# A change to a kernel

A Trainium2 kernel in raw Bass. Each change is traced through the code before it is run; then its result is given, and at the end why.

## The inputs

From the reference program:

~~~python
kernel_name = 'mk_flamingo_gated_d2_seqx_r8_1cfba3'
~~~

The reference program's inputs, by name, type and shape:

~~~text
x: float32 [8, 128, 128]
ctx_1024: float32 [8, 77, 128]
mask_BxSxS2_bk1: bool [8, 128, 77]
g_xattn: float32 [2]
g_ffn: float32 [2]
L0_xattn_W_merge: float32 [128, 128]
L0_xattn_b_merge: float32 [128]
L0_ffn_dw_kernel: float32 [128, 1, 3]
L0_ffn_dw_bias: float32 [128]
L0_ffn_pw_w: float32 [128, 128]
L0_ffn_pw_b: float32 [128]
L0_ffn_router_w: float32 [8, 128]
L0_ffn_router_b: float32 [8]
L0_ffn_expert_w: float32 [8, 128, 128]
L0_ffn_expert_b: float32 [8, 128]
L0_ffn_out_w: float32 [128, 128]
L0_ffn_out_b: float32 [128]
L0_ffn_norm_w: float32 [128]
L0_ffn_ff_down_w: float32 [32, 128]
L0_ffn_ff_down_b: float32 [32]
L0_ffn_ff_up_w: float32 [128, 32]
L0_ffn_ff_up_b: float32 [128]
L1_xattn_W_q: float32 [128, 128]
L1_xattn_b_q: float32 [128]
L1_xattn_W_k: float32 [128, 128]
L1_xattn_b_k: float32 [128]
L1_xattn_W_v: float32 [128, 128]
L1_xattn_b_v: float32 [128]
L1_ffn_router_w: float32 [64, 128]
L1_ffn_correction_bias: float32 [64]
L1_ffn_up_w: float32 [64, 128, 64]
L1_ffn_down_w: float32 [64, 64, 128]
L1_ffn_shared_up_w: float32 [128, 256]
L1_ffn_shared_down_w: float32 [256, 128]
~~~

## The kernel

This version passes the check below. Parts that the changes do not touch are left out, as marked.

~~~python
from contextlib import ExitStack
import concourse.bass as bass
from concourse import mybir
F32 = mybir.dt.float32
F32R = mybir.dt.float32r
U8 = mybir.dt.uint8
ALU = mybir.AluOpType
ACT = mybir.ActivationFunctionType
AX_X = mybir.AxisListType.X
P = 128
NEG_INF = -1e9
PAD = -3.0e38
PICKED = 3.0e38
IS_PICKED = 1.0e38
def columns(**widths):
    at, out = 0, {}
# ... lines 17 to 20 left out
def layout(D, E0, E1, HID, KD):
    cols = columns(merge_T=D, wk=D, wv=D, bk=1, pw_T=D, dwk=KD, dwb=1, pwb=1, r0_T=E0, outw_T=D,
                   ffd_T=HID, wq=D, bq=1, r1_T=E1)
    rows = columns(gates=4, b_merge=D, r0b=E0, out_b=D, norm_w=D, ff_up_b=D, b_v=D, r1b=E1)
    return cols, rows
def flamingo_kernel(nc, x, ctx_tok, ctx_T, mask, w_cols, w_rows, expert_T, expert_b, ff_up, up_w, down_w, out):
    L, B, D = x.shape
    LK = ctx_tok.shape[0]
    E0 = expert_b.shape[1] // D
    HID = ff_up.shape[0]
    E1, HI, SH = 64, 64, 256
    KD = 3
    (C, _), (R, NR) = layout(D, E0, E1, HID, KD)
    T = 4
    HALVES = B // T
    N = T * P
    G8 = 8
    EG = E1 // G8
    TOPG = 4
# ... lines 40 to 59 stand in the diff
                size *= n
            at = taken[arena.name]
            taken[arena.name] = at + size
            assert at + size <= arena.shape[1]
            ap = arena[0:shape[0], at:at + size]
# ... lines 65 to 78 stand in the diff
        eb_hi = sb("eb_hi", [2, E0 * P], F32R)
        eb2 = sb("eb2", [2, E0 * P], F32R)
        neg_row1 = sb("neg_row1", [2, 1])
        ones2f = sb("ones2f", [2, P])
        ones2 = sb("ones2", [2, P], F32R)
        r0_hi = sb("r0_hi", [P, E0], F32R)
# ... lines 85 to 91 stand in the diff
        tg = sb("tg", [P, 4])
        grows = sb("grows", [P, 3, P])
        neg_inf = sb("neg_inf", [P, T, LK])
        neg_half = sb("neg_half", [P, T])
        bn = halves("bn", [P, T, 6])
        mv = halves("mv", [P, T, 2])
        veps = halves("veps", [P, T])
        rstd = halves("rstd", [P, T])
        tok = halves("tok", [P, T, P])
        featT = halves("featT", [P, N])
        KT = halves("KT", [P, T * LK])
        V = halves("V", [LK, T, P])
        att = halves("att", [P, T, LK])
        mx = halves("mx", [P, T])
        nmx = halves("nmx", [P, T])
        total = halves("total", [P, T])
        rs = halves("rs", [P, T])
        G = halves("G", [LK, T, P])
        xb = halves("xb", [P, T, P])
        xr = halves("xr", [P, T, P])
        ucv = halves("ucv", [P, T, P + KD - 1])
        cv = halves("cv", [P, T, P])
        y_hi = [carve(early_r, [P, N]) for _ in range(HALVES)]
        y_lo = [carve(early_r, [P, N]) for _ in range(HALVES)]
        lv = halves("lv", [P, T, 16])
        top = halves("top", [P, T, 32])
# ... lines 118 to 125 stand in the diff
        sg = halves("sg", [P, T, E1])
        sfc = halves("sfc", [P, T, E1])
        g8 = halves("g8", [P, T, G8, 8])
        gv = halves("gv", [P, T, 16])
        gtop = halves("gtop", [P, T, 16])
# ... lines 131 to 148 stand in the diff
            return ap.rearrange("p (t n) -> p t n", t=T)
        per = {
            **{f"ln_var{n}": 1 for n in range(5)}, **{f"ln_rstd{n}": 1 for n in range(5)},
            "q_ready": 1, "q_T": 1, "qT_copied": 1, "kv_done": 1, "kv_copied": 2,
            "scores": 1, "max_ready": 1, "att_exp": 1, "att_ready": 1, "G_done": 1, "G_copied": 1,
            "Y_done": 1, "xb_ready": 1, "x1_ready": 1, "u_ready": 1, "u_T": 1, "conv_ready": 1, "pw_done": 1,
            "pw_silu": 1, "y_ready": 1, "y_rounded": 1, "y_split": 1, "logits0": 1, "lmid_ready": 1, "ltanh": 1,
            "ez_done": 2 * T, "ez_silu": 2 * T, "ew_ready": 2 * T, "rw_ready": 1, "tile_summed": T,
            "comb_T": 1, "comb_copied": 1, "hp_done": 1, "hp_ready": 1, "ssq_ready": 1, "h_ready": 1,
            "h_T": 1, "hT_copied": 1, "ffd_done": 1, "gelu_ready": 1, "ffu_done": 1, "x1b_ready": 1,
# ... lines 159 to 165 stand in the diff
        def sem(name):
            return ctx.enter_context(nc.semaphore(name))
        in_loaded, attn_w_loaded, ffn_w_loaded, expT_loaded = sem("in_loaded"), sem("attn_w_loaded"), sem("ffn_w_loaded"), sem("expT_loaded")
# ... lines 169 to 177 stand in the diff
            instruction.then_inc(sems[name], 1)
        STAGES = 21
        def run_stages(front):
            for k in range(STAGES):
# ... lines 182 to 195 stand in the diff
        def _(sp):
            sp.dma_start(x_in[:], x).then_inc(in_loaded, 16)
            sp.dma_start(W[:, 0:split_w], w_cols[:, 0:split_w]).then_inc(attn_w_loaded, 16)
# ... lines 199 to 205 stand in the diff
                sp.dma_start(out[:, p * T:(p + 1) * T, :], tok[p][:]).then_inc(stored, 16)
            sp.wait_ge(stored, 16 * HALVES)
        @block.gpsimd
        def _(pool):
            nc.gpsimd.memset(ident[:], 0.0).then_inc(pool_setup, 1)
            nc.gpsimd.memset(neg_row1[:], 0.0).then_inc(pool_setup, 1)
            nc.gpsimd.memset(neg_half[:], -0.5).then_inc(pool_setup, 1)
            pool.wait_ge(pool_setup, 3)
            nc.gpsimd.affine_select(out=ident[:], in_=ident[:], compare_op=ALU.not_equal, fill=1.0, base=0,
# ... lines 215 to 223 stand in the diff
            def add_row(dst, src, n, name):
                signal(nc.gpsimd.tensor_tensor(dst, src, grows[:, n:n + 1, :].broadcast_to([P, T, P]), ALU.add), name)
            def front(k, p):
                if k == 0:
                    power(0, p)
                    if p == 0:
                        for q in range(HALVES):
                            nc.gpsimd.memset(ucv[q][:, :, 0:KD - 1], 0.0).then_inc(consts_ready, 1)
                            for pad in (lv, top, gv, gtop):
                                nc.gpsimd.memset(pad[q][:], PAD).then_inc(consts_ready, 1)
                elif k == 2:
                    if p == 0:
                        pool.wait_ge(grows_ready, 1)
                        pool.wait_ge(in_loaded, 32)
                    add_row(xb[p][:], x_in[:, p * T:(p + 1) * T, :], 0, "xb_ready")
                elif k == 5:
                    power(1, p)
                elif k == 6:
                    wait(pool, "x1_ready", p)
                    add_row(xb[p][:], xr[p][:], 1, "x1b_ready")
                elif k == 9:
                    wait(pool, "rw_ready", p)
                    for c in range(2 * T):
                        t, half = divmod(c, 2)
                        wait(pool, "ez_silu", p, c + 1)
                        if p * T + t >= 2:
                            pool.wait_ge(sems["tile_summed"], p * T + t - 1)
                        signal(nc.gpsimd.tensor_tensor(
                            ew[:, t % 2, half * 512:(half + 1) * 512].rearrange("p (e o) -> p e o", o=P),
                            es[:, (p * 2 * T + c) % 3, :].rearrange("p (e o) -> p e o", o=P),
# ... lines 254 to 259 stand in the diff
                    wait(pool, "x2_ready", p)
                    add_row(xb[p][:], xr[p][:], 2, "x2b_ready")
# ... lines 262 to 276 stand in the diff
            act.dma_start(rows[:], w_rows.broadcast_to([P, NR])).then_inc(in_loaded, 16)
            act.dma_start(ctxT[:], ctx_T).then_inc(attn_w_loaded, 16)
            act.dma_start(mask_in[:], mask).then_inc(attn_w_loaded, 16)
            act.dma_start(expT[:], expert_T).then_inc(expT_loaded, 16)
            act.dma_start(eb[:], expert_b.broadcast_to([2, E0 * P])).then_inc(expT_loaded, 16)
            act.wait_ge(in_loaded, 32)
            nc.scalar.activation(tg[:], rows[:, R["gates"]], ACT.Tanh).then_inc(gates_ready, 1)
            def front(k, p):
                if k == 1:
                    wait(act, "kv_done", p)
                    signal(nc.scalar.activation(KT[p][:], F(p, 2)[:, 0:T * LK], ACT.Identity, bias=W[:, C["bk"]]), "kv_copied")
                    signal(nc.scalar.copy(V[p][:], tiles(F(p, 3)[0:LK, :])), "kv_copied")
                elif k == 2:
                    wait(act, "max_ready", p)
                    for t in range(T):
                        last = nc.scalar.activation(att[p][:, t, :], att[p][:, t, :], ACT.Exp, bias=nmx[p][:, t:t + 1],
                                                    accum_out=total[p][:, t:t + 1])
                    signal(last, "att_exp")
                elif k == 3:
                    wait(act, "G_done", p)
                    signal(nc.scalar.copy(G[p][:], tiles(F(p, 2)[0:LK, :])), "G_copied")
                    if p == 1:
                        act.wait_ge(expT_loaded, 32)
                        nc.scalar.copy(exp_hi[:], expT[:]).then_inc(exp_rounded, 1)
                        nc.scalar.copy(eb_hi[:], eb[:]).then_inc(exp_rounded, 1)
# ... lines 302 to 319 left out
                elif k == 11:
                    wait(act, "hp_ready", p)
                    for t in range(T):
                        last = nc.scalar.activation(sq[p][:, t, :], hp[p][:, t, :], ACT.Square, accum_out=total[p][:, t:t + 1])
# ... lines 324 to 330 left out
                elif k == 15:
                    wait(act, "q2_T", p)
                    signal(nc.scalar.copy(featT[p][:], F(p, 1)[:]), "q2T_copied")
                    wait(act, "QT_done", p)
                    signal(nc.scalar.activation(featT[p][:], F(p, 2)[:], ACT.Identity, bias=W[:, C["bq"]]), "QT_copied")
                elif k == 16:
                    wait(act, "max2_ready", p)
                    for t in range(T):
                        last = nc.scalar.activation(att[p][:, t, :], F(p, 0)[:, t * LK:(t + 1) * LK], ACT.Exp, bias=nmx[p][:, t:t + 1],
                                                    scale=SCALE, accum_out=total[p][:, t:t + 1])
                    signal(last, "exp2")
                elif k == 17:
                    wait(act, "P_T", p)
                    signal(nc.scalar.copy(G[p][:], tiles(F(p, 1)[0:LK, :])), "PT_copied")
                elif k == 18:
                    wait(act, "xf_T", p)
                    signal(nc.scalar.copy(x_hi[p][:], F(p, 1)[:]), "xf_rounded")
                elif k == 19:
                    wait(act, "logits1", p)
# ... lines 350 to 372 stand in the diff
            V_ = nc.vector
            chain = [0]
            def mark(instruction):
# ... lines 376 to 382 left out
            def variance(p, src, n):
                for t in range(T):
                    mark(V_.bn_stats(bn[p][:, t, :], src[:, t, :]))
# ... lines 386 to 390 left out
            def normalise(p, src, n, name):
                wait(dve, f"ln_rstd{n}", p)
                for t in range(T):
                    last = V_.tensor_scalar(tok[p][:, t, :], src[:, t, :], mv[p][:, t, 0:1], rstd[p][:, t:t + 1],
                                            ALU.subtract, ALU.mult)
                signal(last, name)
            def row(name):
                return rows[:, R[name]].unsqueeze(1).broadcast_to([P, T, P])
            def front(k, p):
                x_p = x_in[:, p * T:(p + 1) * T, :]
                if k == 0:
                    dve.wait_ge(in_loaded, 32)
                    variance(p, x_p, 0)
                    if p == 0:
                        dve.wait_ge(gates_ready, 1)
                        mark(V_.tensor_scalar(grows[:, 0, :], rows[:, R["b_merge"]], tg[:, 0:1], None, ALU.mult))
                        mark(V_.tensor_scalar(grows[:, 1, :], rows[:, R["ff_up_b"]], tg[:, 2:3], None, ALU.mult))
                        own()
                        V_.tensor_scalar(grows[:, 2, :], rows[:, R["b_v"]], tg[:, 1:2], None, ALU.mult).then_inc(grows_ready, 1)
                    normalise(p, x_p, 0, "q_ready")
                elif k == 1:
# ... lines 412 to 419 stand in the diff
                    wait(dve, "scores", p)
                    link(V_.tensor_scalar(att[p][:], tiles(F(p, 1)[:, 0:T * LK]), SCALE, None, ALU.mult))
                    link(V_.copy_predicated(att[p][:], mask_in[:, p * T:(p + 1) * T, :], neg_inf[:]))
                    link(V_.tensor_reduce(mx[p][:], att[p][:], AX_X, ALU.max))
                    signal(V_.tensor_scalar(nmx[p][:], mx[p][:], -1.0, None, ALU.mult), "max_ready")
                elif k == 3:
                    wait(dve, "att_exp", p)
                    link(V_.reciprocal(rs[p][:], total[p][:]))
                    signal(V_.tensor_tensor(att[p][:], att[p][:], rs[p][:].unsqueeze(2).broadcast_to([P, T, LK]), ALU.mult), "att_ready")
                elif k == 4:
                    wait(dve, "Y_done", p)
                    wait(dve, "xb_ready", p)
                    signal(V_.scalar_tensor_tensor(xr[p][:], tiles(F(p, 0)[:]), tg[:, 0:1], xb[p][:], ALU.mult, ALU.add), "x1_ready")
                    wait(dve, "x1_ready", p)
                    variance(p, xr[p], 1)
# ... lines 435 to 439 left out
                elif k == 5:
                    normalise(p, xr[p], 1, "u_ready")
                    if p == 1:
                        dve.wait_ge(exp_rounded, 2)
                        V_.tensor_tensor(exp_lo[:], expT[:], exp_hi[:].bitcast(F32), ALU.subtract).then_inc(exp_split, 1)
                        V_.scalar_tensor_tensor(eb2[:], eb_hi[:].bitcast(F32), neg_row1[:], eb[:],
                                                ALU.mult, ALU.add).then_inc(exp_split, 1)
# ... lines 447 to 484 left out
                elif k == 11:
# ... lines 486 to 488 left out
                    for t in range(T):
                        last = V_.scalar_tensor_tensor(hp[p][:, t, :], hp[p][:, t, :], rstd[p][:, t:t + 1], rows[:, R["norm_w"]],
# ... lines 491 to 501 left out
                elif k == 16:
                    wait(dve, "scores2", p)
                    link(V_.tensor_reduce(mx[p][:], tiles(F(p, 0)[:, 0:T * LK]), AX_X, ALU.max))
                    signal(V_.tensor_scalar(nmx[p][:], mx[p][:], -SCALE, None, ALU.mult), "max2_ready")
                elif k == 17:
                    wait(dve, "exp2", p)
                    link(V_.reciprocal(rs[p][:], total[p][:]))
                    link(V_.tensor_scalar(rs[p][:], rs[p][:], tg[:, 1:2], None, ALU.mult))
                    wait(dve, "H_done", p)
                    wait(dve, "x2b_ready", p)
                    for t in range(T):
                        mark(V_.scalar_tensor_tensor(xr[p][:, t, :], F(p, 2)[:, t * P:(t + 1) * P], rs[p][:, t:t + 1], xb[p][:, t, :],
                                                     ALU.mult, ALU.add))
                    own()
                    variance(p, xr[p], 4)
                elif k == 18:
# ... lines 518 to 531 stand in the diff
                for t in range(T):
                    for g in range(G8):
                        mark(V_.max(g8[p][:, t, g, :], sfc[p][:, t, g * EG:(g + 1) * EG]))
                own()
                link(V_.tensor_tensor(gv[p][:, :, 0:G8], g8[p][:, :, :, 0], g8[p][:, :, :, 1], ALU.add))
# ... lines 537 to 543 left out
                for t in range(T):
                    mark(V_.scalar_tensor_tensor(
                        sfc[p][:, t, :].rearrange("p (g e) -> p g e", g=G8),
                        gmr[p][:, t, 0:G8].unsqueeze(2).broadcast_to([P, G8, EG]), IS_PICKED,
                        sfc[p][:, t, :].rearrange("p (g e) -> p g e", g=G8), ALU.is_ge, ALU.mult))
                own()
                for t in range(T):
                    mark(V_.max(etop[p][:, t, :], sfc[p][:, t, :]))
                own()
                for t in range(T):
                    mark(V_.match_replace(sc[p][:, t, :], etop[p][:, t, :], sfc[p][:, t, :], PICKED))
                own()
                link(V_.scalar_tensor_tensor(sc[p][:], sc[p][:], IS_PICKED, sg[p][:], ALU.is_ge, ALU.mult))
                link(V_.tensor_reduce(total[p][:], sc[p][:], AX_X, ALU.add))
                link(V_.tensor_scalar(total[p][:], total[p][:], 1e-20, None, ALU.add))
# ... lines 559 to 608 stand in the diff
            def transposes(dst, src, rows_=P):
                for t in range(T):
                    last = nc.tensor.transpose(dst[0:rows_, t * P:(t + 1) * P], src[:, t, :], ident[:])
                return last
            def split3(dst, a, b, start=True, stop=True):
                mm(dst, a[0], b[0], start=start, stop=False)
                mm(dst, a[0], b[1], start=False, stop=False)
                return mm(dst, a[1], b[0], start=False, stop=stop)
            def front(k, p):
                if k == 0:
                    if p == 0:
                        pe.wait_ge(attn_w_loaded, 64)
                    kT = ctxT[:, p * T * LK:(p + 1) * T * LK]
                    mm(F(p, 2)[:, 0:T * LK], W[:, C["wk"]], kT, start=True, stop=True)
                    for t in range(T):
# ... lines 624 to 630 stand in the diff
                    wait(pe, "qT_copied", p)
                    for t in range(T):
                        n = p * T + t
                        last = mm(F(p, 1)[:, t * LK:(t + 1) * LK], featT[p][:, t * P:(t + 1) * P], ctxT[:, n * LK:(n + 1) * LK],
                                  start=True, stop=True)
                    signal(last, "scores")
                elif k == 3:
                    wait(pe, "att_ready", p)
                    wait(pe, "kv_copied", p)
                    for t in range(T):
                        last = mm(F(p, 2)[0:LK, t * P:(t + 1) * P], att[p][:, t, :], W[:, C["merge_T"]], start=True, stop=True)
                    signal(last, "G_done")
                elif k == 4:
                    wait(pe, "G_copied", p)
                    for t in range(T):
                        last = mm(F(p, 0)[:, t * P:(t + 1) * P], ctx_in[:, p * T + t, :], G[p][:, t, :], start=True, stop=True)
# ... lines 647 to 653 left out
                elif k == 7:
                    wait(pe, "y_split", p)
                    for t in range(T):
                        ts = slice(t * P, (t + 1) * P)
                        last = split3(F(p, 2)[:, t * E0:(t + 1) * E0], (y_hi[p][:, ts], y_lo[p][:, ts]), (r0_hi[:], r0_lo[:]))
                    signal(last, "logits0")
                elif k == 9:
                    if p == 0:
                        pe.wait_ge(exp_split, 2)
                    for c in range(2 * T):
                        t, half = divmod(c, 2)
                        ts, cols = slice(t * P, (t + 1) * P), slice(half * 512, (half + 1) * 512)
# ... lines 666 to 669 left out
                elif k == 10:
# ... lines 671 to 673 left out
                    for t in range(T):
                        ts = slice(t * P, (t + 1) * P)
                        mm(F(p, 0)[:, ts], featT[p][:, ts], W[:, C["outw_T"]], start=True, stop=False)
                        mm(F(p, 0)[:, ts], y_hi[p][:, ts], ident_r[:], start=False, stop=False)
                        last = mm(F(p, 0)[:, ts], y_lo[p][:, ts], ident_r[:], start=False, stop=True)
# ... lines 679 to 685 left out
                elif k == 13:
                    wait(pe, "gelu_ready", p)
                    for t in range(T):
                        last = mm(F(p, 0)[:, t * P:(t + 1) * P], gl[p][:, t * P:(t + 1) * P], ffu[:, 0:P], start=True, stop=True)
# ... lines 690 to 693 left out
                elif k == 15:
# ... lines 695 to 697 left out
                    for t in range(T):
                        last = mm(F(p, 0)[:, t * LK:(t + 1) * LK], featT[p][:, t * P:(t + 1) * P], KT[p][:, t * LK:(t + 1) * LK],
                                  start=True, stop=True)
                    signal(last, "scores2")
                elif k == 16:
                    wait(pe, "exp2", p)
                    signal(transposes(F(p, 1), att[p], LK), "P_T")
                elif k == 17:
                    wait(pe, "PT_copied", p)
                    for t in range(T):
                        last = mm(F(p, 2)[:, t * P:(t + 1) * P], G[p][:, t, :], V[p][:, t, :], start=True, stop=True)
                    signal(last, "H_done")
                elif k == 18:
                    wait(pe, "xf_ready", p)
                    signal(transposes(F(p, 1), tok[p]), "xf_T")
                elif k == 19:
                    wait(pe, "x_split", p)
                    for t in range(T):
# ... lines 716 to 774 stand in the diff
    import concourse.bacc as _bacc
    from concourse import mybir as _mybir
    from concourse.bass_utils import run_bass_kernel_spmd as _run
    g = {name: _np.asarray(value) for name, value in inputs.items()}
    D = g["x"].shape[2]
    E0, E1 = g["L0_ffn_expert_w"].shape[0], g["L1_ffn_up_w"].shape[0]
    HID, KD = g["L0_ffn_ff_down_w"].shape[0], g["L0_ffn_dw_kernel"].shape[2]
    (C, _), (R, _) = layout(D, E0, E1, HID, KD)
# ... lines 783 to 789 left out
    by_row = {
        "gates": _np.concatenate([g["g_xattn"], g["g_ffn"]]), "b_merge": g["L0_xattn_b_merge"],
# ... lines 792 to 794 left out
    HI = g["L1_ffn_up_w"].shape[2]
    B = g["x"].shape[0]
    arrays = {
        "x_tok": g["x"].transpose(1, 0, 2), "ctx_tok": g["ctx_1024"].transpose(1, 0, 2),
        "ctx_T": g["ctx_1024"].transpose(2, 0, 1).reshape(D, -1),
        "mask_tok": g["mask_BxSxS2_bk1"].transpose(1, 0, 2),
        "w_cols": _np.concatenate([by_col[name] for name in C], axis=1),
        "w_rows": _np.concatenate([by_row[name] for name in R])[None, :],
# ... lines 803 to 810 stand in the diff
    args = []
    for name in arrays:
        a = arrays[name] = _np.ascontiguousarray(arrays[name])
        args.append(nc.dram_tensor(name, a.shape, _mybir.dt.from_np(a.dtype), kind="ExternalInput").ap())
    out = nc.dram_tensor("out_tok", (g["x"].shape[1], B, D), _mybir.dt.float32, kind="ExternalOutput").ap()
    flamingo_kernel(nc, *args, out)
    r = _run(nc, [arrays], core_ids=[0])
    return _np.ascontiguousarray(r.results[0]["out_tok"].transpose(1, 0, 2))
~~~

## The check

Each version is built for the chip and then run in the instruction-level simulator with its race detector on. The run must end, and the outputs must be finite and agree with the reference within bounds. A version can fail by a data race, a semaphore race, a deadlock, NaN or inf, wrong values, a read of memory that it has not written, or a refusal by the build. The simulator fills memory that was never written with NaN and refuses most reads of bytes that still belong to an earlier tile.

## Change 1, to the kernel above

~~~diff
--- before.py
+++ after.py
@@ -40,20 +40,19 @@
     GW = 512
     EPG = GW // HI
     JB = GW // P
-    ROUTED = E1 * HI // GW
+    GROUPS = 1 + E1 * HI // GW
     SHARED_J = SH // P
-    U = B
+    U = HALVES * JB
     SCALE = float(D) ** -0.5
-    assert L == P and D == P and LK <= P and N == 512 and HALVES * JB == U
-    assert (ROUTED - 2) % 2 == 0
+    assert L == P and D == P and LK <= P and N == 512 and 2 * E1 == P
+    assert (GROUPS - 3) % 2 == 0
     with ExitStack() as ctx:
         def sb(name, shape, dt=F32):
             return ctx.enter_context(nc.sbuf_tensor(name, shape, dt))
         def halves(name, shape, dt=F32):
             return [sb(f"{name}{h}", shape, dt) for h in range(HALVES)]
-        early = sb("early", [P, 2 * U * GW])
         early_r = sb("early_r", [P, 8 * N], F32R)
-        taken = {"early": 0, "early_r": 0}
+        taken = {"early_r": 0}
         def carve(arena, shape):
             size = 1
             for n in shape[1:]:
@@ -65,14 +64,14 @@
             if len(shape) == 3:
                 ap = ap.rearrange("p (a b) -> p a b", b=shape[2])
             return ap
-        x_in = carve(early, [P, B, P])
-        ctx_in = carve(early, [LK, B, P])
-        ctxT = carve(early, [P, B * LK])
+        x_in = sb("x_in", [P, B, P])
+        ctx_in = sb("ctx_in", [LK, B, P])
+        ctxT = sb("ctxT", [P, B * LK])
         mask_in = sb("mask_in", [P, B, LK], U8)
         W = sb("W", [P, w_cols.shape[1]])
         rows = sb("rows", [P, NR])
         ffu = sb("ffu", [HID, P + 1])
-        expT = carve(early, [P, E0 * P])
+        expT = sb("expT", [P, E0 * P])
         exp_hi = carve(early_r, [P, E0 * P])
         exp_lo = carve(early_r, [P, E0 * P])
         eb = sb("eb", [2, E0 * P])
@@ -85,7 +84,7 @@
         r0_lo = sb("r0_lo", [P, E0], F32R)
         r1_hi = sb("r1_hi", [P, E1], F32R)
         r1_lo = sb("r1_lo", [P, E1], F32R)
-        up_sb = sb("up_sb", [P, (ROUTED + 1) * GW])
+        up_sb = sb("up_sb", [P, up_w.shape[1]])
         down_sb = sb("down_sb", [P, down_w.shape[1]])
         ident = sb("ident", [P, P])
         ident_r = sb("ident_r", [P, P], F32R)
@@ -118,8 +117,8 @@
         mr = halves("mr", [P, T, 16])
         mid = halves("mid", [P, T])
         rw = halves("rw", [P, T, E0])
-        es = carve(early, [P, 3, GW])
-        ew = carve(early, [P, 2, E0 * P])
+        es = sb("es", [P, 3, GW])
+        ew = sb("ew", [P, 2, E0 * P])
         hp = halves("hp", [P, T, P])
         sq = halves("sq", [P, T, P])
         gl = halves("gl", [HID, N])
@@ -131,18 +130,23 @@
         gmr = halves("gmr", [P, T, 16])
         etop = halves("etop", [P, T, 8])
         sc = halves("sc", [P, T, E1])
+        c_parts = halves("c_parts", [P, T, 2 * E1], F32R)
+        c_T = halves("c_T", [P, N], F32R)
+        pick = sb("pick", [P, E1])
         x_hi = halves("x_hi", [P, N], F32R)
         x_lo = halves("x_lo", [P, N], F32R)
         wu_hi = [sb(f"wu_hi{s}", [P, GW], F32R) for s in range(2)]
         wu_lo = [sb(f"wu_lo{s}", [P, GW], F32R) for s in range(2)]
         wd_hi = [sb(f"wd_hi{s}", [P, GW], F32R) for s in range(2)]
         wd_lo = [sb(f"wd_lo{s}", [P, GW], F32R) for s in range(2)]
-        u = [early[:, s * U * GW:(s + 1) * U * GW].rearrange("p (t w) -> p t w", w=GW) for s in range(2)]
+        sel = [sb(f"sel{s}", [P, GW], F32R) for s in range(2)]
+        relu = [es[:, s, :] for s in range(2)]
+        u = [ew[:, s // 2, (s % 2) * N:(s % 2 + 1) * N] for s in range(4)]
         hid = [h[:].rearrange("p t n -> p (t n)") for h in hp]
         hid_hi = [early_r[:, s * N:(s + 1) * N] for s in range(4)]
         hid_lo = [early_r[:, s * N:(s + 1) * N] for s in range(4, 8)]
         banks = [ctx.enter_context(nc.psum_tensor(f"bank{n}", [P, 512], F32)) for n in range(8)]
-        z_bank, uT_bank, acc_bank = banks[0:2], banks[2:4], banks[4:6]
+        z_bank, c_bank, acc_bank, T_bank = banks[0:2], banks[2:4], banks[4:6], banks[6:8]
         def F(p, n):
             return banks[4 * p + n]
         def tiles(ap):
@@ -159,7 +163,7 @@
             "x2_ready": 1, "x2b_ready": 1, "q2_ready": 1, "q2_T": 1, "q2T_copied": 1, "QT_done": 1,
             "QT_copied": 1, "scores2": 1, "max2_ready": 1, "exp2": 1, "P_T": 1, "PT_copied": 1,
             "H_done": 1, "xf_ready": 1, "xf_T": 1, "xf_rounded": 1, "x_split": 1, "logits1": 1, "sigmoid": 1,
-            "c_ready": 1, "sc_ready": 1,
+            "c_ready": 1, "sc_ready": 2, "c_split": 1, "c_turned": 1, "cT_ready": 1,
             "acc_copied": 1, "acc_T": 1, "out_ready": 1,
         }
         sems = {name: ctx.enter_context(nc.semaphore(name)) for name in per}
@@ -169,9 +173,9 @@
         up_loaded, down_loaded, stored = sem("up_loaded"), sem("down_loaded"), sem("stored")
         pool_setup, ident_ready, consts_ready, gates_ready = sem("pool_setup"), sem("ident_ready"), sem("consts_ready"), sem("gates_ready")
         grows_ready, exp_rounded, exp_split, dve_chain = sem("grows_ready"), sem("exp_rounded"), sem("exp_split"), sem("dve_chain")
-        z_done, u_done, uT_done = sem("z_done"), sem("u_done"), sem("uT_done")
+        z_done, relu_done, u_done, hid_done = sem("z_done"), sem("relu_done"), sem("u_done"), sem("hid_done")
         squared, lo_done, down_done = sem("squared"), sem("lo_done"), sem("down_done")
-        wu_ready, wd_ready = sem("wu_ready"), sem("wd_ready")
+        wu_ready, wd_ready, sel_ready = sem("wu_ready"), sem("wd_ready"), sem("sel_ready")
         def wait(eng, name, p, k=None):
             eng.wait_ge(sems[name], p * per[name] + (per[name] if k is None else k))
         def signal(instruction, name):
@@ -182,14 +186,23 @@
                 for p in range(HALVES):
                     front(k, p)
         def run_groups(eng, group):
-            group(0, 0)
-            with eng.Fori(0, (ROUTED - 2) // 2) as i:
-                group(i * 2 + 1, 1)
+            group(1, 1)
+            with eng.Fori(0, (GROUPS - 3) // 2) as i:
                 group(i * 2 + 2, 0)
-            group(ROUTED - 1, 1)
-            group(ROUTED, 0)
-        def is_shared(g):
-            return isinstance(g, int) and g == ROUTED
+                group(i * 2 + 3, 1)
+            group(GROUPS - 1, 0)
+        SHARED_UNITS = HALVES * SHARED_J
+        def base(q):
+            if isinstance(q, int):
+                return SHARED_UNITS + (q - 1) * U if q else 0
+            return q * U + (SHARED_UNITS - U)
+        def later(n, k):
+            return not isinstance(n, int) or n >= k
+        def group_columns(q):
+            if isinstance(q, int):
+                at = SH + (q - 1) * GW if q else 0
+                return slice(at, at + (GW if q else SH))
+            return bass.ds(q * GW + (SH - GW), GW)
         block = ctx.enter_context(nc.Block())
         split_w = C["pw_T"].start
         @block.sync
@@ -199,7 +212,7 @@
             sp.dma_start(ctx_in[:], ctx_tok).then_inc(attn_w_loaded, 16)
             sp.dma_start(W[:, split_w:], w_cols[:, split_w:]).then_inc(ffn_w_loaded, 16)
             sp.dma_start(ffu[:], ff_up).then_inc(ffn_w_loaded, 16)
-            sp.dma_start(up_sb[:, 0:up_w.shape[1]], up_w).then_inc(up_loaded, 16)
+            sp.dma_start(up_sb[:], up_w).then_inc(up_loaded, 16)
             sp.dma_start(down_sb[:], down_w).then_inc(down_loaded, 16)
             for p in range(HALVES):
                 wait(sp, "out_ready", p)
@@ -215,9 +228,10 @@
                                     pattern=[[-1, P]], channel_multiplier=1).then_inc(ident_ready, 1)
             nc.gpsimd.affine_select(out=neg_row1[:], in_=neg_row1[:], compare_op=ALU.not_equal, fill=-1.0, base=-1,
                                     pattern=[[0, 1]], channel_multiplier=1).then_inc(ident_ready, 1)
+            pool.wait_ge(ident_ready, 1)
+            nc.gpsimd.tensor_tensor(pick[:], ident[:, 0:E1], ident[:, E1:], ALU.add).then_inc(ident_ready, 1)
             nc.gpsimd.memset(neg_inf[:], NEG_INF).then_inc(consts_ready, 1)
             nc.gpsimd.memset(ones2f[:], 1.0).then_inc(consts_ready, 1)
-            nc.gpsimd.memset(up_sb[:, up_w.shape[1]:], 0.0).then_inc(consts_ready, 1)
             def power(n, p):
                 wait(pool, f"ln_var{n}", p)
                 signal(nc.gpsimd.tensor_tensor(rstd[p][:], veps[p][:], neg_half[:], ALU.pow), f"ln_rstd{n}")
@@ -254,6 +268,19 @@
                             rw[p][:, t, half * 4:half * 4 + 4].unsqueeze(2).broadcast_to([P, 4, P]), ALU.mult), "ew_ready")
                 elif k == 11:
                     power(2, p)
+                elif k == 12 and p == 1:
+                    pool.wait_ge(up_loaded, 16)
+                    pool.wait_ge(down_loaded, 16)
+                    for q in range(2):
+                        w = group_columns(q)
+                        n = w.stop - w.start
+                        for hi, lo, src, ready in ((wu_hi, wu_lo, up_sb, wu_ready), (wd_hi, wd_lo, down_sb, wd_ready)):
+                            nc.gpsimd.tensor_copy(hi[q][:, 0:n], src[:, w]).then_inc(ready, 1)
+                            pool.wait_ge(ready, q * 2 + 1)
+                            nc.gpsimd.tensor_tensor(lo[q][:, 0:n], src[:, w], hi[q][:, 0:n].bitcast(F32),
+                                                    ALU.subtract).then_inc(ready, 1)
+                    nc.gpsimd.tensor_copy(sel[1][:].rearrange("p (e i) -> p e i", i=HI),
+                                          pick[:, 0:EPG].unsqueeze(2).broadcast_to([P, EPG, HI])).then_inc(sel_ready, 1)
                 elif k == 14:
                     power(3, p)
                 elif k == 15:
@@ -262,15 +289,18 @@
                 elif k == 18:
                     power(4, p)
             def unit(n, r):
+                pool.wait_ge(hid_done, n + 1)
                 pool.wait_ge(squared, n + 1)
-                if not isinstance(n, int) or n >= 4:
+                if later(n, 4):
                     pool.wait_ge(down_done, n - 3)
                 nc.gpsimd.tensor_tensor(hid_lo[r % 4][:], hid[r % 2][:], hid_hi[r % 4][:].bitcast(F32),
                                         ALU.subtract).then_inc(lo_done, 1)
-            def group(g, parity):
-                for r in range(HALVES * SHARED_J if is_shared(g) else U):
-                    unit(g * U + r, r)
+            def group(q, parity):
+                for r in range(U):
+                    unit(base(q) + r, r)
             run_stages(front)
+            for r in range(SHARED_UNITS):
+                unit(r, r)
             run_groups(pool, group)
         @block.scalar
         def _(act):
@@ -350,23 +380,52 @@
                     signal(nc.scalar.activation(sg[p][:], tiles(F(p, 0)[:, 0:T * E1]), ACT.Sigmoid), "sigmoid")
                 elif k == 20:
                     wait(act, "c_ready", p)
-                    signal(nc.scalar.activation(sc[p][:], sc[p][:], ACT.Sqrt), "sc_ready")
-            def unit(n, r):
-                act.wait_ge(uT_done, n + 1)
-                later = not isinstance(n, int)
-                if later or n >= 2:
-                    act.wait_ge(lo_done, n - 1)
-                nc.scalar.activation(hid[r % 2][:], uT_bank[r % 2][:], ACT.Square)
-                if later or n >= 4:
+                    signal(nc.scalar.activation(c_parts[p][:, :, 0:E1], sc[p][:], ACT.Sqrt), "sc_ready")
+                    signal(nc.scalar.activation(sfc[p][:], sc[p][:], ACT.Sqrt), "sc_ready")
+                    wait(act, "c_turned", p)
+                    signal(nc.scalar.copy(c_T[p][:], T_bank[p][:]), "cT_ready")
+            def rounded(n, r):
+                act.wait_ge(u_done, n + 1)
+                if later(n, 4):
                     act.wait_ge(down_done, n - 3)
-                nc.scalar.activation(hid_hi[r % 4][:], uT_bank[r % 2][:], ACT.Square).then_inc(squared, 1)
-            def group(g, parity):
-                for r in range(HALVES * SHARED_J if is_shared(g) else U):
-                    unit(g * U + r, r)
-            run_stages(front)
+                nc.scalar.activation(hid_hi[r % 4][:], u[r % 4][:], ACT.Square).then_inc(squared, 1)
+            def group(q, parity):
+                last = isinstance(q, int) and q + 1 == GROUPS
+                for r in range(U):
+                    n = base(q) + r
+                    act.wait_ge(z_done, n + 1)
+                    act.wait_ge(u_done, n - 1)
+                    nc.scalar.activation(relu[r % 2][:], z_bank[r % 2][:], ACT.Relu).then_inc(relu_done, 1)
+                    if r > 0 or not (isinstance(q, int) and q == 1):
+                        rounded(n - 1, r - 1)
+                    if r == 1 and not last:
+                        at = slice(q * EPG, (q + 1) * EPG) if isinstance(q, int) else bass.ds(q * EPG, EPG)
+                        nc.scalar.activation(sel[1 - parity][:].rearrange("p (e i) -> p e i", i=HI),
+                                             pick[:, at].unsqueeze(2).broadcast_to([P, EPG, HI]),
+                                             ACT.Copy).then_inc(sel_ready, 1)
+                    if r == 2 and not last:
+                        nc.scalar.activation(wu_hi[1 - parity][:], up_sb[:, group_columns(q + 1)], ACT.Copy).then_inc(wu_ready, 1)
+                    if r == 5 and not last:
+                        act.wait_ge(down_done, base(q))
+                        nc.scalar.activation(wd_hi[1 - parity][:], down_sb[:, group_columns(q + 1)], ACT.Copy).then_inc(wd_ready, 1)
+            def shared():
+                for r in range(SHARED_UNITS):
+                    act.wait_ge(z_done, r + 1)
+                    nc.scalar.activation(u[r % 4][:], z_bank[r % 2][:], ACT.Relu).then_inc(u_done, 1)
+                    act.wait_ge(u_done, r + 1)
+                    if r >= 2:
+                        act.wait_ge(lo_done, r - 1)
+                    nc.scalar.activation(hid[r % 2][:], u[r % 4][:], ACT.Square).then_inc(hid_done, 1)
+                    rounded(r, r)
+            for k in range(STAGES):
+                if k == STAGES - 1:
+                    shared()
+                for p in range(HALVES):
+                    front(k, p)
             run_groups(act, group)
+            rounded(base(GROUPS) - 1, U - 1)
             for p in range(HALVES):
-                act.wait_ge(down_done, ROUTED * U + (p + 1) * SHARED_J)
+                act.wait_ge(down_done, base(GROUPS - 1) + (p + 1) * JB)
                 signal(nc.scalar.copy(featT[p][:], acc_bank[p][:]), "acc_copied")
         @block.vector
         def _(dve):
@@ -412,8 +471,8 @@
                     wait(dve, "q_T", p)
                     signal(V_.tensor_copy(featT[p][:], F(p, 0)[:]), "qT_copied")
                     if p == 1:
-                        dve.wait_ge(ident_ready, 2)
-                        dve.wait_ge(consts_ready, 3 + 5 * HALVES)
+                        dve.wait_ge(ident_ready, 3)
+                        dve.wait_ge(consts_ready, 2 + 5 * HALVES)
                         mark(V_.tensor_copy(ident_r[:], ident[:]))
                         mark(V_.tensor_copy(ones2[:], ones2f[:]))
                 elif k == 2:
@@ -518,14 +577,10 @@
                     normalise(p, xr[p], 4, "xf_ready")
                     wait(dve, "xf_rounded", p)
                     signal(V_.tensor_tensor(x_lo[p][:], F(p, 1)[:], x_hi[p][:].bitcast(F32), ALU.subtract), "x_split")
-                    if p == 1:
-                        dve.wait_ge(up_loaded, 16)
-                        dve.wait_ge(down_loaded, 16)
-                        split_up(0, 0)
-                        split_down(0, 0)
-                        split_up(1, 1)
                 elif k == 20:
                     route(p)
+                    wait(dve, "sc_ready", p)
+                    signal(V_.tensor_tensor(c_parts[p][:, :, E1:], sfc[p][:], c_parts[p][:, :, 0:E1].bitcast(F32), ALU.subtract), "c_split")
             def route(p):
                 wait(dve, "sigmoid", p)
                 link(V_.tensor_tensor(sfc[p][:], sg[p][:], rows[:, R["r1b"]].unsqueeze(1).broadcast_to([P, T, E1]), ALU.add))
@@ -559,50 +614,33 @@
                 link(V_.reciprocal(rs[p][:], total[p][:]))
                 signal(V_.scalar_tensor_tensor(sc[p][:], sc[p][:], 2.5, rs[p][:].unsqueeze(2).broadcast_to([P, T, E1]),
                                                ALU.mult, ALU.mult), "c_ready")
-            def split_up(q, slot):
-                src = up_sb[:, q * GW:(q + 1) * GW] if isinstance(q, int) else up_sb[:, bass.ds(q * GW, GW)]
-                V_.tensor_copy(wu_hi[slot][:], src).then_inc(wu_ready, 1)
-                dve.wait_ge(wu_ready, q * 2 + 1)
-                V_.tensor_tensor(wu_lo[slot][:], src, wu_hi[slot][:].bitcast(F32), ALU.subtract).then_inc(wu_ready, 1)
-            def split_down(q, slot, w=GW):
-                src = down_sb[:, q * GW:q * GW + w] if isinstance(q, int) else down_sb[:, bass.ds(q * GW, w)]
-                V_.tensor_copy(wd_hi[slot][:, 0:w], src).then_inc(wd_ready, 1)
-                dve.wait_ge(wd_ready, q * 2 + 1)
-                V_.tensor_tensor(wd_lo[slot][:, 0:w], src, wd_hi[slot][:, 0:w].bitcast(F32), ALU.subtract).then_inc(wd_ready, 1)
-            def gated_relu(q, slot, t, g=None):
-                dve.wait_ge(z_done, q * U + t + 1)
-                if is_shared(q):
-                    w = SHARED_J * P
-                    V_.tensor_scalar(u[slot][:, t, 0:w], z_bank[t % 2][:, 0:w], 0.0, None, ALU.max).then_inc(u_done, 1)
-                else:
-                    weights = sc[t // T][:, t % T, :]
-                    weights = weights[:, q * EPG:(q + 1) * EPG] if isinstance(q, int) else weights[:, bass.ds(q * EPG, EPG)]
-                    V_.scalar_tensor_tensor(u[slot][:, t, :].rearrange("p (e i) -> p e i", i=HI),
-                                            z_bank[t % 2][:].rearrange("p (e i) -> p e i", i=HI), 0.0,
-                                            weights.unsqueeze(2).broadcast_to([P, EPG, HI]), ALU.max, ALU.mult).then_inc(u_done, 1)
-            def group(g, parity):
-                if is_shared(g):
-                    return
-                nxt = g + 1
+            def rest(q, slot, hi, lo, src, ready):
+                dve.wait_ge(ready, q * 2 + 1)
+                V_.tensor_tensor(lo[slot][:], src[:, group_columns(q)], hi[slot][:].bitcast(F32), ALU.subtract).then_inc(ready, 1)
+            def hidden(n, r):
+                dve.wait_ge(u_done, n + 1)
+                dve.wait_ge(lo_done, n - 1)
+                V_.tensor_tensor(hid[r % 2][:], u[r % 4][:], u[r % 4][:], ALU.mult).then_inc(hid_done, 1)
+            def group(q, parity):
+                last = isinstance(q, int) and q + 1 == GROUPS
                 for r in range(U):
-                    if r == 0 and (not isinstance(g, int) or g >= 1):
-                        dve.wait_ge(uT_done, g * U)
-                    gated_relu(nxt, 1 - parity, r)
-                    if r == 2 and not (isinstance(g, int) and g + 2 > ROUTED):
-                        split_up(g + 2, parity)
-                    if r == 5:
-                        if not isinstance(g, int) or g >= 1:
-                            dve.wait_ge(down_done, g * U)
-                        split_down(nxt, 1 - parity, SHARED_J * P if is_shared(nxt) else GW)
+                    n = base(q) + r
+                    dve.wait_ge(relu_done, n - SHARED_UNITS + 1)
+                    dve.wait_ge(squared, n - 3)
+                    dve.wait_ge(hid_done, n - 3)
+                    V_.tensor_tensor(u[r % 4][:], relu[r % 2][:], c_bank[r % 2][:], ALU.mult).then_inc(u_done, 1)
+                    if r > 0 or not (isinstance(q, int) and q == 1):
+                        hidden(n - 1, r - 1)
+                    if r == 3 and not last:
+                        rest(q + 1, 1 - parity, wu_hi, wu_lo, up_sb, wu_ready)
+                    if r == 6 and not last:
+                        rest(q + 1, 1 - parity, wd_hi, wd_lo, down_sb, wd_ready)
             run_stages(front)
-            for p in range(HALVES):
-                wait(dve, "sc_ready", p)
-            for r in range(U):
-                gated_relu(0, 0, r)
             run_groups(dve, group)
+            hidden(base(GROUPS) - 1, U - 1)
             for p in range(HALVES):
                 wait(dve, "acc_T", p)
-                signal(V_.scalar_tensor_tensor(tok[p][:], tiles(uT_bank[p][:]), tg[:, 3:4], xr[p][:], ALU.mult, ALU.add), "out_ready")
+                signal(V_.scalar_tensor_tensor(tok[p][:], tiles(T_bank[p][:]), tg[:, 3:4], xr[p][:], ALU.mult, ALU.add), "out_ready")
         @block.tensor
         def _(pe):
             mm = nc.tensor.matmul
@@ -624,7 +662,7 @@
                         last = mm(F(p, 3)[0:LK, t * P:(t + 1) * P], kT[:, t * LK:(t + 1) * LK], W[:, C["wv"]], start=True, stop=True)
                     signal(last, "kv_done")
                     if p == 0:
-                        pe.wait_ge(ident_ready, 2)
+                        pe.wait_ge(ident_ready, 3)
                     wait(pe, "q_ready", p)
                     signal(transposes(F(p, 0), tok[p]), "q_T")
                 elif k == 1:
@@ -716,59 +754,62 @@
                         ts = slice(t * P, (t + 1) * P)
                         last = split3(F(p, 0)[:, t * E1:(t + 1) * E1], (x_hi[p][:, ts], x_lo[p][:, ts]), (r1_hi[:], r1_lo[:]))
                     signal(last, "logits1")
-            def up(q, slot, t):
-                w = SHARED_J * P if is_shared(q) else GW
-                if not isinstance(q, int) or q * U + t >= 2:
-                    pe.wait_ge(u_done, q * U + t - 1)
-                p, ts = t // T, slice((t % T) * P, (t % T + 1) * P)
-                split3(z_bank[t % 2][:, 0:w], (x_hi[p][:, ts], x_lo[p][:, ts]),
-                       (wu_hi[slot][:, 0:w], wu_lo[slot][:, 0:w])).then_inc(z_done, 1)
-            def across(g, slot, r, blocks):
+                elif k == 20:
+                    wait(pe, "c_split", p)
+                    signal(transposes(T_bank[p], c_parts[p][:].bitcast(F32)), "c_turned")
+            LAG = 4
+            def up(q, slot, r, blocks):
                 p, j = divmod(r, blocks)
-                n = g * U + r
-                pe.wait_ge(u_done, g * U + (p + 1) * T)
-                if not isinstance(n, int) or n >= 2:
-                    pe.wait_ge(squared, n - 1)
-                for t in range(T):
-                    last = nc.tensor.transpose(uT_bank[r % 2][:, t * P:(t + 1) * P], u[slot][:, p * T + t, j * P:(j + 1) * P], ident[:])
-                last.then_inc(uT_done, 1)
-            def down(g, slot, r, blocks):
+                n = base(q) + r
+                js = slice(j * P, (j + 1) * P)
+                if later(n, 2):
+                    pe.wait_ge(u_done, n - 1)
+                z = split3(z_bank[r % 2][:], (wu_hi[slot][:, js], wu_lo[slot][:, js]), (x_hi[p][:], x_lo[p][:]))
+                if isinstance(q, int) and q == 0:
+                    z.then_inc(z_done, 1)
+                    return
+                if isinstance(q, int) and q == 1 and j == 0:
+                    wait(pe, "cT_ready", p)
+                mm(c_bank[r % 2][:], sel[slot][:, js], c_T[p][:], start=True, stop=True).then_inc(z_done, 1)
+            def down(n, slot, r, blocks):
                 p, j = divmod(r, blocks)
-                pe.wait_ge(lo_done, g * U + r + 1)
+                pe.wait_ge(lo_done, n + 1)
                 js = slice(j * P, (j + 1) * P)
-                first = isinstance(g, int) and g == 0 and j == 0
-                final = is_shared(g) and j == blocks - 1
                 split3(acc_bank[p][:], (wd_hi[slot][:, js], wd_lo[slot][:, js]), (hid_hi[r % 4][:], hid_lo[r % 4][:]),
-                       start=first, stop=final).then_inc(down_done, 1)
-            LAG = 2
-            def group(g, parity):
-                units = HALVES * SHARED_J if is_shared(g) else U
-                blocks = units // HALVES
-                for r in range(units):
-                    if not is_shared(g):
-                        if r == 0:
-                            pe.wait_ge(wu_ready, g * 2 + 4)
-                        up(g + 1, 1 - parity, r)
-                    across(g, parity, r, blocks)
+                       start=isinstance(n, int) and n < SHARED_UNITS and j == 0,
+                       stop=isinstance(n, int) and n >= base(GROUPS - 1) and j == blocks - 1).then_inc(down_done, 1)
+            def group(q, parity):
+                first = isinstance(q, int) and q == 1
+                for r in range(U):
+                    n = base(q) + r
+                    if r == 0:
+                        pe.wait_ge(wu_ready, q * 2 + 2)
+                        pe.wait_ge(sel_ready, q)
+                    up(q, parity, r, JB)
                     if r >= LAG:
                         if r == LAG:
-                            pe.wait_ge(wd_ready, g * 2 + 2)
-                        down(g, parity, r - LAG, blocks)
-                    elif not isinstance(g, int) or g >= 1:
-                        down(g - 1, 1 - parity, U - LAG + r, JB)
-                if is_shared(g):
-                    for r in range(units - LAG, units):
-                        down(g, parity, r, blocks)
-            run_stages(front)
-            pe.wait_ge(wu_ready, 2)
-            wait(pe, "sigmoid", 0)
-            for r in range(U):
-                up(0, 0, r)
+                            pe.wait_ge(wd_ready, q * 2 + 2)
+                        down(n - LAG, parity, r - LAG, JB)
+                    elif not first:
+                        down(n - LAG, 1 - parity, U - LAG + r, JB)
+            for k in range(STAGES):
+                if k == STAGES - 1:
+                    pe.wait_ge(wu_ready, 2)
+                    wait(pe, "sigmoid", 1)
+                    for r in range(SHARED_UNITS):
+                        up(0, 0, r, SHARED_J)
+                    pe.wait_ge(wd_ready, 2)
+                    for r in range(SHARED_UNITS):
+                        down(r, 0, r, SHARED_J)
+                for p in range(HALVES):
+                    front(k, p)
             run_groups(pe, group)
+            for r in range(U - LAG, U):
+                down(base(GROUPS - 1) + r, 0, r, JB)
             for p in range(HALVES):
                 wait(pe, "acc_copied", p)
                 for t in range(T):
-                    last = nc.tensor.transpose(uT_bank[p][:, t * P:(t + 1) * P], featT[p][:, t * P:(t + 1) * P], ident[:])
+                    last = nc.tensor.transpose(T_bank[p][:, t * P:(t + 1) * P], featT[p][:, t * P:(t + 1) * P], ident[:])
                 signal(last, "acc_T")
 def kernel(**inputs):
     import numpy as _np
@@ -803,8 +844,8 @@
         "expert_T": g["L0_ffn_expert_w"].transpose(2, 0, 1).reshape(D, -1),
         "expert_b": g["L0_ffn_expert_b"].reshape(1, -1),
         "ff_up": _np.concatenate([g["L0_ffn_ff_up_w"].T, g["L0_ffn_ff_down_b"][:, None]], axis=1),
-        "up_w": _np.concatenate([g["L1_ffn_up_w"].transpose(1, 0, 2).reshape(D, -1), g["L1_ffn_shared_up_w"]], axis=1),
-        "down_w": _np.concatenate([g["L1_ffn_down_w"].reshape(E1 * HI, D), g["L1_ffn_shared_down_w"]])
+        "up_w": _np.concatenate([g["L1_ffn_shared_up_w"], g["L1_ffn_up_w"].transpose(1, 0, 2).reshape(D, -1)], axis=1),
+        "down_w": _np.concatenate([g["L1_ffn_shared_down_w"], g["L1_ffn_down_w"].reshape(E1 * HI, D)])
         .reshape(-1, 128, D).transpose(1, 0, 2).reshape(128, -1),
     }
     nc = _bacc.Bacc("TRN2", target_bir_lowering=False, num_devices=1)
~~~

### Trace

1. Hunks, in the diff's order.
 - Constants: `GROUPS = 9` replaces `ROUTED = 8`; `U = HALVES * JB = 8`.
 - `early` goes; `x_in`, `ctx_in`, `ctxT`, `expT`, `es`, `ew` become own tensors. `up_sb` shrinks.
 - New: `c_parts`, `c_T`, `pick`, `sel`. `relu` views `es` and `u` views `ew`. Banks are now z 0-1, c 2-3, acc 4-5, T 6-7.
 - Semaphores: `uT_done` goes; `relu_done`, `hid_done`, `sel_ready`, `c_split`, `c_turned`, `cT_ready` come; `sc_ready` counts 2.
 - `run_groups`, `base`, `group_columns`: the shared group is now group 0.
 - Pool builds `pick`, weight splits 0 and 1, and `sel[1]`. ACT takes relu, rounding, weight hi parts and later `sel`. DVE takes the c multiply, the square and lo parts. PE computes hidden-major with `LAG = 4`.
 - Host: shared columns come first in `up_w` and `down_w`.

2. Does it fit? With the largest sizes, LK = HID = 128, bytes per partition are: `early_r` 16384; x_in/ctx_in/ctxT/expT 16384; mask 1024; W 3900; rows 2864; ffu 516; three eb tensors 12288; small rows and routers 1604; up and down 34816; idents 1024; tg, grows, neg_inf, neg_half 3616; statistics 448; tok to cv (ten halves) 41024; lv, top, mr, mid, rw 2336; es and ew 14336; hp, sq, gl 12288; routing 9984; c_parts, c_T, pick 8448; x_hi/x_lo 8192; wu/wd 16384; sel 4096. The sum is 211956. The Trainium skill's SBUF page gives about 208 KiB usable, 212992 bytes. About 1 KiB remains, enough for rounding the small tensors up to 32 bytes. A smaller LK leaves more. It fits, narrowly.

3. Index arithmetic. `base(1)=4`, `base(2)=12`, `base(8)=60`, `base(9)=68`. The symbolic form `q * U - 4` gives 12 at q=2 and 52 at q=7, the same. Columns: q=1 gives 256; symbolic q*512-256 gives 256 at q=1 and 3840..4352 at q=8, the end of `up_sb`. Every base is a multiple of 4, so r%4 and n%4 agree, and r-1 = -1 gives slots 3 and 1, correct for the preceding r=7. The loop runs groups 2..7 with parities 0,1; slots match.

4. Is the algebra right? `pick[k,e]` is 1 for k=e and k=64+e. `sel` repeats each expert 64 times, so `sel.T @ c_T` is c_hi + c_lo on each hidden row, in (e,i) order as in `up_w`. `up` yields [128 hidden, 512 tokens]. relu(z)*sqrt(c), squared, is c*relu(z)^2; shared units skip c. `down` yields [D, tokens], as the final transpose expects. `start` falls at n=0 and n=2, one per acc bank; `stop` at n=63 and 67.

5. Pool setup. `pool.wait_ge(ident_ready, 1)` follows two selects. Can the second alone meet it? Each core takes its share in order, so the first completes no later than the second. `pick` makes the count 3, and both waits are 3. `consts_ready` gets 2 + 10, matching the new wait. Pool later reads `pick` with no direct wait on 3. DVE waits 3 at k=1, and Pool has since waited on later DVE signals such as `x1_ready`, which closes that read. ACT's reads follow a `z_done` from PE, which also waited for 3.

6. Weight semaphores. Pool brings `wu_ready` and `wd_ready` to 4, waiting on each hi part (1, then 3). ACT's fifth `wu_ready` comes at q=1, r=2, behind z_done 7, behind PE's wait for 4. Its fifth `wd_ready` comes at r=5 behind z_done 10; PE's up at r=5 follows its `wd_ready` 4 wait at r=4. DVE waits 5 and makes 6; PE waits 6 for q=2. In a middle trip q=4, ACT makes 11, DVE 12, and PE waits 12 for q=5. `sel_ready` 2 comes behind z_done 6, after PE waited for 1. No increment can stand in for another.

7. Weight overwrites. `sel` and `wu_hi` of slot 1-parity were last read by ups of q-1, finished once z_done of group q is seen. `wd_hi` waits `down_done >= base(q)`, all downs before the group. DVE's lo writes follow those through the ready semaphore.

8. Shared stage. PE waits `sigmoid` 2, so banks 0 and 4 are read; `x_split` covers banks 1 and 5. ACT makes u_done 1..4, waits on each before squaring, and waits lo_done 1 and 2 before reusing `hid`. Pool has no stage after 18, so its units can run. PE's downs 0..3 finish, then `front(20)`.

9. Routing tail. ACT writes hi and the full root into `sfc` after `c_ready`; DVE waits `sc_ready` 2 and 4, writes lo and signals `c_split`. PE transposes, ACT copies to `c_T`, and PE waits `cT_ready` at j=0. No engine waits here on something behind its own later work. Bank 6 was last read by DVE before `xf_ready`. Bank 7 was last read by ACT's copy into `V` at k=1, and PE waits `kv_copied` at k=3.

10. First routed unit, n=4. PE needs u_done 3, then z and c; one increment on c covers both, since matmuls complete in order. ACT writes `relu[0]`, relu_done 1. DVE needs relu_done 1, squared 1, hid_done 1, and makes u_done 5. Could that precede ACT's fourth? ACT waited u_done 4 before relu. For `hid_done`, DVE's fifth needs relu_done 2 from a later ACT instruction; the ScalarE queue is strict FIFO, per the PSUM page. At n=5, DVE's `hidden(4,0)` needs u_done 5 and lo_done 3.

11. Reuse at general n. PE rewrites z and c slots after u_done n-1; that DVE multiply had waited for relu, so both readers are finished. ACT rewrites `relu` after u_done n-1. DVE rewrites u after both readers of n-4. hid_hi and hid_lo wait for the down of four units earlier. `hid` waits the Pool read two units earlier.

12. Can the ring stall? PE step n waits for lo of n-4, whose ACT and DVE work lies at step n-3. ACT's rounding of n-1 needs the down of n-5, issued at PE step n-1. DVE's hidden n-1 needs lo of n-3, from ACT step n-2. ACT at r=5 needs PE's r=3. All point backwards. At the end rounded(67) and hidden(67) run, PE drains 64..67, and ACT waits 64 and 68.

13. Operand legality. The DVE multiply has one PSUM input; Pool touches only SBUF; F32R operands come from writes into F32R tensors. The c transposes read a float32 view with float32 `ident`.

14. No fault is found. The riskiest access is the shared use of `u_done` and `hid_done` by ACT and DVE, closed by `dve.wait_ge(relu_done, n - SHARED_UNITS + 1)`; the tight space sum is second. The forecast is a pass.

Verdict before the run: it passes the check (chance of passing: 83 in 100).

### Result

The version passed the check.

## Why change 1 passed

A near version failed with a data race:

~~~text
PsumBankConflict: PSUM bank conflict (core 0): Activation READ(bank0) and the earlier PE WRITE(bank0) both use PSUM bank 0, partitions 0-31, and nothing orders them: the earlier instruction is PE instruction #265 and engine Activation is only synchronized with PE instructions through #259.
Prior Instruction I-1965 :  PE Matmult out=[dt.float32@bank0_set:[[512, 128], [1, 512]]] in=[dt.float32r@x_hi1_set:[[512, 128], [1, 512]], dt.float32r@wu_lo0_set:[[512, 128], [1, 128]]] start_tensor_calc=False stop_tensor_calc=True tile_size=(128, 128) tile_position=(0, 0)  update:S[z_done]++1
[cut]
~~~

From that version to this one (the hunks that bear on the fault; 5 others are left out):

~~~diff
--- before.py
+++ after.py
@@ -194,5 +194,7 @@
         SHARED_UNITS = HALVES * SHARED_J
         def base(q):
-            return SHARED_UNITS + (q - 1) * U if isinstance(q, int) else q * U + (SHARED_UNITS - U)
+            if isinstance(q, int):
+                return SHARED_UNITS + (q - 1) * U if q else 0
+            return q * U + (SHARED_UNITS - U)
         def later(n, k):
             return not isinstance(n, int) or n >= k
~~~

The easiest place to break is the shared stage, where group 0 has four units and the others eight. `up(0, 0, r, SHARED_J)` takes `n = base(q) + r` and waits for the previous reader of its z bank only `if later(n, 2)`. The line `return SHARED_UNITS + (q - 1) * U if q else 0` makes `base(0)` 0. Units 2 and 3 therefore wait for `u_done` 1 and 2, which ACT's Relu reads of banks 0 and 1 signal.

In the near version `base(0)` is 4 - 8 = -4. The units get n = -4 to -1, so `later(n, 2)` is false for all four and PE never waits. The message fits unit 2: bank 0, moving operand `x_hi1`, stationary operand `wu_lo0`, update `z_done`. This is the last matmul of its `split3`. With three matmuls per unit, #259 ends unit 0 and #265 ends unit 2, so ACT's conflicting read is the Relu of unit 0.

The deciding rule, in the message and in the Trainium skill's PSUM page, is that two engines on one bank and quadrant must be ordered. The four-slot `u` and the DVE waits on `squared` and `hid_done` that guard it govern SBUF reuse and do not enter this message.

On a chip. No chip run of this version is shown, and a pass in the simulator leaves that open.

The trace in hindsight. The forecast was right. The byte sum in step 2 recounts to 211956, assuming that left-out lines allocate nothing more. The decisive spot was only half covered: step 3 lists `base(1)` onward and leaves out `base(0)`, and step 8 follows the ACT side of the shared stage but not PE's `u_done` wait. Step 11 gives the general reuse rule, "PE rewrites z and c slots after u_done n-1", without testing it at units 2 and 3. The pass settles the tight space sum.

To carry over. When a first group gets a different unit count and its index feeds guards such as `later(n, 2)`, evaluate the base function at group 0 and check that the first reuse of each PSUM bank still waits for its reader.
